# A change to a kernel

A Trainium2 kernel in Tile for eight cores. Each change is traced through the code before it is run; then its result is given, and at the end why.

## The inputs

From the reference program:

~~~python
kernel_name = 'mk_sandwich_d1_jaxref_r8_72153a'
~~~

The reference program's inputs, by name, type and shape, before any split over the cores:

~~~text
L0_attn_x: bfloat16 [2, 2048, 128]
L0_attn_wq: bfloat16 [128, 1024]
L0_attn_wk_down: bfloat16 [128, 64]
L0_attn_wv_down: bfloat16 [128, 64]
L0_attn_wk_up: bfloat16 [32, 128]
L0_attn_wv_up: bfloat16 [32, 128]
L0_attn_wo: bfloat16 [1024, 128]
L0_ffn_w1_w: bfloat16 [512, 128]
L0_ffn_w1_s: bfloat16 [512]
L0_ffn_w2_w: bfloat16 [512, 128]
L0_ffn_w2_s: bfloat16 [512]
L0_ffn_h1_w: bfloat16 [512, 512]
L0_ffn_h1_s: bfloat16 [512]
L0_ffn_h2_w: bfloat16 [512, 512]
L0_ffn_h2_s: bfloat16 [512]
L0_ffn_w3_w: bfloat16 [128, 512]
L0_ffn_w3_s: bfloat16 [128]
~~~

## The kernel

This version passes the check below.

~~~python
import numpy as np
import concourse.bass as bass
import concourse.tile as tile
from concourse import mybir
from concourse.libnrt import PhysicalAddress, get_dma_mask_from_physical, logical_to_physical_core_id
ACT = mybir.ActivationFunctionType
ALU = mybir.AluOpType
F32 = mybir.dt.float32
BF16 = mybir.dt.bfloat16
EPS = 1e-5
SCALE = 128.0 ** -0.5
def _mask(src, dst):
    return 0xFFFF if src == dst else get_dma_mask_from_physical(src, dst)
def _phys(arm, r):
    return logical_to_physical_core_id(arm.logical - arm.logical % 8 + r, arm.node_id_4)
def root_of(arm):
    dst = _phys(arm, 0)
    return PhysicalAddress.from_phys(dst, node_id=arm.node_id_4), _mask(_phys(arm, arm.logical % 8), dst)
def total_inc(arm):
    return sum(_mask(_phys(arm, r), _phys(arm, 0)).bit_count() for r in range(8))
def input_shard_spec():
    return {"L0_attn_x": ("core_a", None, None)}
def kernel(tc, ins, outs):
    nc = tc.nc
    V, S, G, PE = nc.vector, nc.scalar, nc.gpsimd, nc.tensor
    out = outs[0]
    x = ins["L0_attn_x"]
    import contextlib
    st = contextlib.ExitStack()
    with st:
        cp = st.enter_context(tc.sbuf_pool(name="const", bufs=1))
        wk = st.enter_context(tc.sbuf_pool(name="work", bufs=2))
        pp = st.enter_context(tc.sbuf_pool(name="probs", bufs=4))
        ps_stack = contextlib.ExitStack()
        ps_v = st.enter_context(tc.psum_pool(name="ps_v", bufs=1))
        ps_m = st.enter_context(tc.psum_pool(name="ps_m", bufs=3))
        ps_s = ps_stack.enter_context(tc.psum_pool(name="ps_s", bufs=2))
        def const(shape, dt, name):
            return cp.tile(shape, dt, name=name)
        def misc(shape, dt):
            return ps_m.tile(shape, dt, name="misc", tag="misc")
        x_sb = [const([128, 4, 128], BF16, f"x{j}") for j in range(4)]
        xv = x[0].rearrange("(j p c) d -> j p c d", j=4, p=128)
        wq_sb = const([128, 1024], BF16, "wq")
        wkd = const([128, 64], BF16, "wkd")
        wvd = const([128, 64], BF16, "wvd")
        wku = const([32, 128], BF16, "wku")
        wvu = const([32, 128], BF16, "wvu")
        wo_sb = const([128, 8, 128], BF16, "wo")
        nc.scalar.dma_start(out=wq_sb[:], in_=ins["L0_attn_wq"][:, :])
        nc.sync.dma_start(out=x_sb[0][:], in_=xv[0])
        nc.sync.dma_start(out=x_sb[1][:], in_=xv[1])
        nc.scalar.dma_start(out=wku[:], in_=ins["L0_attn_wk_up"][:, :])
        nc.sync.dma_start(out=wkd[:], in_=ins["L0_attn_wk_down"][:, :])
        nc.sync.dma_start(out=wvd[:], in_=ins["L0_attn_wv_down"][:, :])
        wn, sc = {}, {}
        for n in ("w1", "w2", "h1", "h2"):
            sc[n] = const([128, 4], BF16, f"{n}s")
            nc.sync.dma_start(out=sc[n][:], in_=ins[f"L0_ffn_{n}_s"].rearrange("(p t) -> p t", t=4))
        s3 = const([128, 1], BF16, "s3")
        nc.sync.dma_start(out=s3[:], in_=ins["L0_ffn_w3_s"].rearrange("(p t) -> p t", t=1))
        nc.sync.dma_start(out=x_sb[2][:], in_=xv[2])
        nc.sync.dma_start(out=x_sb[3][:], in_=xv[3])
        nc.sync.dma_start(out=wvu[:], in_=ins["L0_attn_wv_up"][:, :])
        nc.sync.dma_start(out=wo_sb[:], in_=ins["L0_attn_wo"].rearrange("(h e) d -> e h d", e=128))
        for n in ("w1", "w2", "h1", "h2"):
            src = ins[f"L0_ffn_{n}_w"]
            wn[n] = const([128, 4, src.shape[1]], BF16, f"{n}n")
            nc.sync.dma_start(out=wn[n][:], in_=src.rearrange("(p t) i -> p t i", t=4))
        w3n = const([128, 512], BF16, "w3n")
        nc.sync.dma_start(out=w3n[:], in_=ins["L0_ffn_w3_w"][:, :])
        order = tc.manual_schedule(engines={mybir.EngineType.PE, mybir.EngineType.Activation,
                                            mybir.EngineType.DVE, mybir.EngineType.Pool})
        order.__enter__()
        cpe = PE.snap(PE.partition_id() % 4, min_val=0, max_val=3)
        heat_ps = ps_v.tile([128, 512], F32, name="pv")
        def heat(k, n=512):
            for _ in range(k):
                PE.matmul(heat_ps[:, 0:n].rearrange("p (a q) -> p a q", q=128), lhsT=ident[:],
                          rhs=ident[:, None, :].to_broadcast([128, n // 128, 128]), start=True, stop=True)
        ident = const([128, 128], BF16, "ident")
        nhalf = const([128, 4], F32, "nhalf")
        epst = const([128, 1], F32, "epst")
        wk4 = const([128, 2, 2, 32], BF16, "wk4")
        wqk = const([128, 4, 2, 2, 32], BF16, "wqk")
        warm = const([128, 2], F32, "warm")
        KT = [const([128, 512], BF16, f"KT{j}") for j in range(4)]
        QT = [const([128, 4, 128], BF16, f"QT{j}") for j in range(4)]
        VL = [const([128, 4, 2, 33], BF16, f"VL{j}") for j in range(4)]
        dg = [[const([128, 2, 4, 128], BF16, f"dg{a}{t}") for t in range(4)] for a in range(2)]
        mask4 = const([128, 4, 32], BF16, "mask4")
        mask = const([128, 32], BF16, "mask")
        gat = const([128, 4, 8, 128], BF16, "gat")
        res = const([128, 4, 128], BF16, "res")
        V.memset(ident[:], 1.0)
        V.memset(epst[:], EPS)
        S.activation(warm[:, 0:1], epst[:], ACT.Sqrt)
        G.affine_select(out=ident[:], in_=ident[:], compare_op=ALU.is_equal, fill=0.0,
                        base=0, pattern=[[-1, 128]], channel_multiplier=1)
        V.memset(mask4[:], 1.0)
        V.memset(nhalf[:], -0.5)
        V.memset(wk4[:], 0.0)
        for t in range(1, 4):
            V.memset(dg[0][t][:, :, :, 0:32 * t], 0.0)
        cidx = V.snap(V.partition_id() % 4, min_val=0, max_val=3)
        def late_consts():
            G.memset(wqk[:].bitcast(F32), 0.0)
            for j in range(4):
                G.memset(VL[j][:, :, :, 32:33], 1.0)
            for cp_ in range(4):
                blk = mask4[32 * cp_:32 * cp_ + 32]
                G.affine_select(out=blk, in_=blk, compare_op=ALU.is_ge, fill=0.0,
                                base=-cp_, pattern=[[1, 4], [4, 32]], channel_multiplier=-4)
        def late_memsets():
            for t in range(1, 4):
                V.memset(dg[1][t][:, :, :, 0:32 * t], 0.0)
        def gat_memset(j):
            G.memset(gat[:, j].bitcast(F32), 0.0)
        wkuT = const([128, 32], BF16, "wkuT")
        wqT = const([128, 8, 128], BF16, "wqT")
        def wq_trans(hh):
            t = misc([128, 4, 128], BF16)
            for h in range(4):
                PE.transpose(t[:, h, :], wq_sb[:, (4 * hh + h) * 128:(4 * hh + h + 1) * 128], ident[:])
            S.copy(wqT[:, 4 * hh:4 * hh + 4, :], t[:])
        def wku_trans():
            t = misc([128, 512], BF16)
            PE.transpose(t[:, 0:32], wku[:], ident[0:32, 0:32])
            V.tensor_copy(wkuT[:], t[:, 0:32])
        def wqk_mm():
            t = misc([128, 2, 4, 32], F32)
            for h in range(8):
                PE.matmul(t[:, h // 4, h % 4, :], lhsT=wqT[:, h, :], rhs=wkuT[:], start=True, stop=True)
            S.copy(wqk[:, :, :, 0, :], t[:].rearrange("p g r l -> p r g l"))
        wvuT = const([128, 32], BF16, "wvuT")
        wvo = const([128, 2, 128], BF16, "wvo")
        def prep_wvo():
            t = misc([128, 512], BF16)
            PE.transpose(t[:, 0:32], wvu[:], ident[0:32, 0:32])
            V.tensor_copy(wvuT[:], t[:, 0:32])
            yield
            t = misc([128, 2, 128], F32)
            for h in range(8):
                g, r = h // 4, h % 4
                PE.matmul(t[32 * r:32 * r + 32, g, :], lhsT=wvuT[:], rhs=wo_sb[:, h, :], start=True, stop=True)
            m = wk.tile([128, 2], F32, name="wvom")
            V.tensor_reduce(m[:], t[:], axis=mybir.AxisListType.X, op=ALU.add)
            V.tensor_scalar(m[:], m[:], -1.0 / 128, None, op0=ALU.mult)
            for g in range(2):
                V.tensor_scalar(wvo[:, g, :], t[:, g, :], m[:, g:g + 1], None, op0=ALU.add)
            yield
        wT = {n: const([128, 4, 128], BF16, f"{n}T") for n in ("w1", "w2", "w3")}
        for n in ("h1", "h2"):
            wT[n] = const([128, 4, 4, 128], BF16, f"{n}T")
        def prep_ffn(n):
            if n == "w3":
                dgm = const([128, 128], BF16, "dg_w3")
                G.tensor_tensor(dgm[:], ident[:], s3[:].to_broadcast([128, 128]), op=ALU.mult)
                cen = const([128, 128], BF16, "cen_w3")
                G.memset(cen[:], -1.0 / 128)
                G.tensor_tensor(cen[:], cen[:], s3[:].to_broadcast([128, 128]), op=ALU.mult)
                yield
                t = misc([128, 4, 128], F32)
                wv = w3n[:].rearrange("d (p t) -> d t p", t=4)
                for ti in range(4):
                    PE.matmul(t[:, ti, :], lhsT=wv[:, ti, :], rhs=dgm[:], start=True, stop=False)
                    PE.matmul(t[:, ti, :], lhsT=wv[:, ti, :], rhs=cen[:], start=False, stop=True)
                V.tensor_copy(wT[n][:], t[:])
                yield
                return
            dgm = const([128, 4, 128], BF16, f"dg_{n}")
            if n == "w2":
                s = const([128, 4], BF16, "w2sh")
                G.tensor_scalar(s[:], sc[n][:], 0.5, None, op0=ALU.mult)
            else:
                s = sc[n]
            for t in range(4):
                G.tensor_tensor(dgm[:, t, :], ident[:], s[:, t:t + 1].to_broadcast([128, 128]), op=ALU.mult)
            yield
            if n in ("w1", "w2"):
                t = misc([128, 4, 128], F32)
                for to in range(4):
                    PE.matmul(t[:, to, :], lhsT=wn[n][:, to, :], rhs=dgm[:, to, :], start=True, stop=True)
                V.tensor_copy(wT[n][:], t[:])
                yield
            else:
                for ti in range(4):
                    t = misc([128, 4, 128], F32)
                    for to in range(4):
                        wv = wn[n][:, to, :].rearrange("o (p t) -> o t p", t=4)
                        PE.matmul(t[:, to, :], lhsT=wv[:, ti, :], rhs=dgm[:, to, :], start=True, stop=True)
                    V.tensor_copy(wT[n][:, ti], t[:])
                    yield
        def rstd_of(var_ap, n, nm):
            r = wk.tile([128, n], F32, name=f"r_{nm}")
            e = wk.tile([128, n], F32, name=f"e_{nm}")
            V.tensor_scalar(e[:], var_ap, EPS, None, op0=ALU.add)
            G.tensor_tensor(r[:], e[:], nhalf[:, 0:n], op=ALU.pow)
            return r
        st0 = [const([128, 4, 6], F32, f"stt{j}") for j in range(4)]
        mv0 = [const([128, 4, 2], F32, f"mv0{j}") for j in range(4)]
        r0 = [const([128, 4], F32, f"r0{j}") for j in range(4)]
        xns = [const([128, 4, 128], BF16, f"xn{j}") for j in range(4)]
        xnTs = [const([128, 4, 4, 32], BF16, f"xnT{j}") for j in range(4)]
        def bn(j, cs):
            for c in cs:
                V.bn_stats(st0[j][:, c, :], x_sb[j][:, c, :])
        def aggr(j):
            for c in range(4):
                V.bn_aggr(mv0[j][:, c, :], st0[j][:, c, :])
        def sqrt_rstd(j):
            S.activation(r0[j][:], mv0[j][:, :, 1], ACT.Sqrt, bias=epst[:, 0:1])
        def norm(j):
            for c in range(4):
                V.tensor_scalar(xns[j][:, c, :], x_sb[j][:, c, :], mv0[j][:, c, 0:1], r0[j][:, c:c + 1],
                                op0=ALU.subtract, op1=ALU.mult)
        def trans(j):
            tp = misc([128, 4, 128], BF16)
            for c in range(4):
                PE.transpose(tp[:, c, :], xns[j][:, c, :], ident[:])
            V.tensor_copy(xnTs[j][:], tp[:].rearrange("d c (t p) -> d t c p", t=4))
        def kproj(j):
            kp = misc([128, 512], F32)
            PE.matmul(kp[:], lhsT=wk4[:].rearrange("p a b l -> p (a b l)"),
                      rhs=xnTs[j][:].rearrange("d t c p -> d (t c p)"), start=True, stop=True)
            return kp
        def qproj(j, split=False):
            qp = misc([128, 4, 128], F32)
            qb = misc([128, 4, 128], F32) if split else qp
            for r_ in range(4):
                PE.matmul((qp if r_ < 2 else qb)[:, r_, :].rearrange("p (t i) -> p t i", t=4),
                          lhsT=wqk[:, r_].rearrange("p a b l -> p (a b l)"),
                          rhs=xnTs[j][:, :, bass.ds(cpe, 1), :].rearrange("d t o p -> d t (o p)"),
                          start=True, stop=True)
            if split:
                S.copy(QT[j][:, 2:4], qb[:, 2:4])
                V.tensor_copy(QT[j][:, 0:2], qp[:, 0:2])
            else:
                V.tensor_copy(QT[j][:], qp[:])
        def vproj(j):
            vp = misc([128, 4, 2, 32], F32)
            for t in range(4):
                PE.matmul(vp[:, t].rearrange("k g l -> k (g l)"), lhsT=xnTs[j][:, t].rearrange("d c p -> d (c p)"),
                          rhs=wvd[:], start=True, stop=True)
            V.tensor_copy(VL[j][:, :, :, 0:32], vp[:])
        def kfull(j):
            kp = kproj(j)
            V.tensor_copy(KT[j][:], kp[:])
        def stats0(j):
            bn(j, range(4))
            aggr(j)
            e = wk.tile([128, 4], F32, name="e_ln0")
            V.tensor_scalar(e[:], mv0[j][:, :, 1], EPS, None, op0=ALU.add)
            G.tensor_tensor(r0[j][:], e[:], nhalf[:], op=ALU.pow)
        x2s = [const([128, 128], F32, f"x2_{j}") for j in range(4)]
        xfT = [const([128, 128], BF16, f"xfT{j}") for j in range(4)]
        def stats(src, nm):
            s6 = wk.tile([128, 6], F32, name="s6")
            mv = wk.tile([128, 2], F32, name=f"mv{nm}")
            V.bn_stats(s6[:], src)
            V.bn_aggr(mv[:], s6[:])
            return mv, rstd_of(mv[:, 1:2], 1, nm)
        def post(j):
            on = ons[j]
            tp = misc([128, 2, 128], BF16)
            for g in range(2):
                PE.transpose(tp[:, g, :], on[:, 4 * g:4 * g + 4, :].rearrange("q r l -> q (r l)"), ident[:])
            onT = wk.tile([128, 2, 128], BF16, name="onT")
            V.tensor_copy(onT[:], tp[:])
            yield
            yield
            ap_ = misc([128, 128], F32)
            for g in range(2):
                PE.matmul(ap_[:], lhsT=onT[:, g, :], rhs=wvo[:, g, :], start=(g == 0), stop=(g == 1))
            _, r = stats(ap_[:], "ln1")
            yield
            yield
            V.scalar_tensor_tensor(x2s[j][:], ap_[:], r[:, 0:1],
                                   x_sb[j][:, bass.ds(cidx, 1), :].rearrange("p o d -> p (o d)"),
                                   op0=ALU.mult, op1=ALU.add)
            mv, r = stats(x2s[j][:], "ln2")
            yield
            yield
            xf = wk.tile([128, 128], BF16, name="xf")
            V.tensor_scalar(xf[:], x2s[j][:], mv[:, 0:1], r[:, 0:1], op0=ALU.subtract, op1=ALU.mult)
            yield
            yield
            tp = misc([128, 128], BF16)
            PE.transpose(tp[:], xf[:], ident[:])
            V.tensor_copy(xfT[j][:], tp[:])
            yield
        hA = [const([128, 4, 128], BF16, f"hA{j}") for j in range(4)]
        def ffn1(j):
            pa = misc([128, 4, 128], F32)
            for t in range(4):
                PE.matmul(pa[:, t, :], lhsT=wT["w1"][:, t, :], rhs=xfT[j][:], start=True, stop=True)
            yield
            pb = misc([128, 4, 128], F32)
            for t in range(4):
                PE.matmul(pb[:, t, :], lhsT=wT["w2"][:, t, :], rhs=xfT[j][:], start=True, stop=True)
            th = wk.tile([128, 4, 128], F32, name="th")
            S.activation(th[:], pa[:], ACT.Tanh, scale=0.5)
            u = wk.tile([128, 4, 128], F32, name="u")
            V.scalar_tensor_tensor(u[:], th[:], 1.0, pa[:], op0=ALU.add, op1=ALU.mult)
            V.tensor_tensor(hA[j][:], u[:], pb[:], op=ALU.mult)
            yield
        tail_pool = []
        def big():
            return tail_pool[0].tile([128, 4, 128], F32, name="big")
        hG = {}
        def hid_mm(n, j, src, ph):
            for to in range(4):
                for ti in range(4):
                    PE.matmul(ph[:, to, :], lhsT=wT[n][:, ti, to, :], rhs=src[:, ti, :],
                              start=(ti == 0), stop=(ti == 3))
        def hid_gelu(n, j, ph):
            hG[n, j] = wk.tile([128, 4, 128], BF16, name=f"g{n}")
            S.activation(hG[n, j][:], ph[:], ACT.Gelu)
        def out_mm(j):
            pf = misc([128, 128], F32)
            for ti in range(4):
                PE.matmul(pf[:], lhsT=hG["h2", j][:, ti, :], rhs=wT["w3"][:, ti, :], start=(ti == 0), stop=(ti == 3))
            return pf
        def out_stats(pf):
            return stats(pf[:], "ln3")[1]
        def out_res(j, pf, r):
            V.scalar_tensor_tensor(res[:, j, :], pf[:], r[:, 0:1], x2s[j][:], op0=ALU.mult, op1=ALU.add)
        def hid_split(n, src):
            pa, pb = big(), big()
            ph = [pa[:, 0, :], pa[:, 1, :], pb[:, 0, :], pb[:, 1, :]]
            def mm(to, ti):
                PE.matmul(ph[to], lhsT=wT[n][:, ti, to, :], rhs=src[:, ti, :],
                          start=(ti == 0 and to % 2 == 0), stop=(ti == 3), skip_group_check=True)
            for ti in range(2):
                for to in range(4):
                    mm(to, ti)
            for to in range(4):
                for ti in range(2, 4):
                    mm(to, ti)
            g = const([128, 4, 128], BF16, f"last{n}")
            S.activation(g[:, 0:2], pa[:, 0:2], ACT.Gelu)
            S.activation(g[:, 2:4], pb[:, 0:2], ACT.Gelu)
            return g
        steps = []
        for j in range(4):
            dt = [(j, j, t, True) for t in range(4)]
            ot = [(j, k, t, False) for k in range(j) for t in range(4)]
            seq = ot[:4] + [e for p in zip(dt, ot[4:8]) for e in p] + ot[8:] if j > 1 else ot + dt
            steps += [(*e, i == 0, i == len(seq) - 1) for i, e in enumerate(seq)]
        N = len(steps)
        sps, Ps, pvs, ons = {}, {}, {}, {}
        def emit_s(n):
            j, jk, t, diag, first, last = steps[n]
            q0 = 32 * t if diag else 0
            w = 4 * (128 - q0)
            sps[n] = ps_s.tile([128, 2, 512], F32, name="sps")
            for g in range(2):
                PE.matmul(sps[n][:, g, 0:w], lhsT=KT[jk][64 * g:64 * g + 64, t * 128:(t + 1) * 128],
                          rhs=QT[j][64 * g:64 * g + 64, :, q0:128], start=True, stop=True)
        def emit_exp(n):
            j, jk, t, diag, first, last = steps[n]
            q0 = 32 * t if diag else 0
            w = 4 * (128 - q0)
            P = dg[j % 2][t] if diag else pp.tile([128, 2, 4, 128], BF16, name="P")
            Ps[n] = P
            S.activation(P[:, :, :, q0:128], sps[n][:, :, 0:w].rearrange("k g (r q) -> k g r q", r=4),
                         ACT.Exp, scale=SCALE)
            if diag:
                pm = P[:, :, :, q0:q0 + 32].rearrange("k g r q -> k (g r) q")
                G.tensor_tensor(pm, pm, mask[:, None, :].to_broadcast([128, 8, 32]), op=ALU.mult)
        def emit_pv(n):
            j, jk, t, diag, first, last = steps[n]
            if first:
                pvs[j] = ps_v.tile([128, 512], F32, name="pv")
            pvt = pvs[j]
            pv = pvt[:, 0:264].rearrange("p (h e) -> p h e", h=8)
            for h in range(8):
                g, r = h // 4, h % 4
                PE.matmul(pv[:, h, :], lhsT=Ps[n][:, g, r, :], rhs=VL[jk][:, t, g, :],
                          start=(first and h == 0), stop=last, skip_group_check=True)
            PE.matmul(pvt[:, 264:392], lhsT=ident[:], rhs=ident[:], start=False, stop=True, skip_group_check=True)
            if last:
                rc = wk.tile([128, 8], F32, name="rc")
                V.reciprocal(rc[:], pv[:, :, 32])
                on = const([128, 8, 32], BF16, f"on{j}")
                V.tensor_tensor(on[:], pv[:, :, 0:32], rc[:, :, None].to_broadcast([128, 8, 32]), op=ALU.mult)
                ons[j] = on
        def run(g):
            for _ in g:
                pass
        def chain(*gs):
            for g in gs:
                yield from g
        def call(f, *a):
            f(*a)
            yield
        def blanks(k):
            for _ in range(k):
                yield
        def U(f, *a):
            return lambda: f(*a)
        def dve_rstd(j):
            e = wk.tile([128, 4], F32, name="e_ln0")
            V.tensor_scalar(e[:], mv0[j][:, :, 1], EPS, None, op0=ALU.add)
            G.tensor_tensor(r0[j][:], e[:], nhalf[:], op=ALU.pow)
        wvo_g = prep_wvo()
        wg = {n: prep_ffn(n) for n in ("w1", "w2", "h1", "h2", "w3")}
        late_consts()
        heat(6)
        bn(0, range(4))
        aggr(0)
        sqrt_rstd(0)
        wq_trans(0)
        bn(1, [0])
        V.reciprocal(r0[0][:], r0[0][:])
        V.tensor_copy(wk4[:, :, 0, :], wkd[:].rearrange("p (g l) -> p g l", g=2))
        next(wg["w1"])
        wq_trans(1)
        wku_trans()
        norm(0)
        heat(1)
        wqk_mm()
        S.activation(warm[:, 1:2], epst[:], ACT.Exp)
        bn(1, [1, 2])
        trans(0)
        heat(1)
        bn(1, [3])
        aggr(1)
        dve_rstd(1)
        kp = kproj(0)
        V.tensor_copy(KT[0][:, 0:256], kp[:, 0:256])
        qproj(0, True)
        S.copy(KT[0][:, 256:512], kp[:, 256:512])
        next(wg["w2"])
        heat(1)
        emit_s(0)
        emit_s(1)
        vproj(0)
        V.tensor_copy(mask[:], mask4[:, bass.ds(cidx, 1), :].rearrange("p o q -> p (o q)"))
        norm(1)
        heat(2)
        trans(1)
        heat(1)
        W = lambda n: U(next, wg[n])
        post_g, ffn_g = {}, {}
        units = {n: [] for n in range(48)}
        def at(n, *fs):
            units[n] += fs
        def chain_at(g, start, gaps):
            n = start
            for gp in gaps:
                at(n, U(next, g))
                n += gp
        at(1, U(qproj, 1, True))
        at(2, U(kfull, 1))
        at(3, U(vproj, 1), U(stats0, 2))
        at(4, U(next, wvo_g), U(late_memsets))
        at(5, U(norm, 2))
        at(6, U(next, wvo_g), W("h1"))
        at(7, U(trans, 2))
        at(8, U(stats0, 3))
        at(9, U(qproj, 2))
        at(10, U(kfull, 2))
        at(11, U(vproj, 2), U(norm, 3))
        at(12, W("w1"), W("h2"))
        at(13, W("w2"))
        at(14, U(trans, 3))
        at(16, U(qproj, 3))
        at(17, U(kfull, 3))
        at(18, U(vproj, 3))
        for i, n in enumerate((19, 20, 21, 22)):
            at(n, W("h1"))
            at(n + 7, W("h2"))
        at(24, W("w3"))
        at(31, W("w3"))
        for i in range(4):
            at(25 + i, U(gat_memset, i))
        pending = []
        lat = {}
        for n in range(N):
            emit_exp(n)
            if n + 2 < N:
                emit_s(n + 2)
            while pending and n >= pending[0] + (2 if steps[pending[0]][3] else 1):
                m = pending.pop(0)
                emit_pv(m)
                if steps[m][5]:
                    j = steps[m][0]
                    lat[j] = chain(blanks(1), post(j), ffn1(j))
            pending.append(n)
            for j in list(lat):
                if next(lat[j], "end") == "end":
                    del lat[j]
            for f in units[n]:
                f()
        while lat:
            for j in list(lat):
                if next(lat[j], "end") == "end":
                    del lat[j]
        ph = {}
        for j in range(2):
            ph[j] = misc([128, 4, 128], F32)
            hid_mm("h1", j, hA[j], ph[j])
        for m in pending:
            emit_pv(m)
        ps_stack.close()
        with tc.collective(replica_groups=[list(range(8))], shared_outs=[gat[:]], sems=4) as cc:
            tail_pool.append(st.enter_context(tc.psum_pool(name="ps_t", bufs=4)))
            p3 = post(3)
            hid_gelu("h1", 0, ph[0])
            hid_gelu("h1", 1, ph[1])
            ph[2] = big()
            hid_mm("h1", 2, hA[2], ph[2])
            next(p3)
            hid_gelu("h1", 2, ph[2])
            for i in range(2):
                next(p3)
            q = {}
            for j in range(2):
                q[j] = big()
                hid_mm("h2", j, hG["h1", j], q[j])
                hid_gelu("h2", j, q[j])
            pf, r3 = {}, {}
            for i in range(2):
                next(p3)
            pf[0] = out_mm(0)
            for i in range(2):
                next(p3)
            r3[0] = out_stats(pf[0])
            run(p3)
            pa = big()
            for t in range(4):
                PE.matmul(pa[:, t, :], lhsT=wT["w1"][:, t, :], rhs=xfT[3][:], start=True, stop=True)
            pb = big()
            for t in range(4):
                PE.matmul(pb[:, t, :], lhsT=wT["w2"][:, t, :], rhs=xfT[3][:], start=True, stop=True)
            th = wk.tile([128, 4, 128], F32, name="th")
            u = wk.tile([128, 4, 128], F32, name="u")
            for i in range(2):
                hs = slice(2 * i, 2 * i + 2)
                S.activation(th[:, hs], pa[:, hs], ACT.Tanh, scale=0.5)
            for i in range(2):
                hs = slice(2 * i, 2 * i + 2)
                V.scalar_tensor_tensor(u[:, hs], th[:, hs], 1.0, pa[:, hs], op0=ALU.add, op1=ALU.mult)
                V.tensor_tensor(hA[3][:, hs], u[:, hs], pb[:, hs], op=ALU.mult)
            out_res(0, pf[0], r3[0])
            q[2] = big()
            hid_mm("h2", 2, hG["h1", 2], q[2])
            hid_gelu("h2", 2, q[2])
            pf[1] = out_mm(1)
            r3[1] = out_stats(pf[1])
            g1 = hid_split("h1", hA[3])
            pf[2] = out_mm(2)
            out_res(1, pf[1], r3[1])
            r3[2] = out_stats(pf[2])
            hG["h2", 3] = hid_split("h2", g1)
            out_res(2, pf[2], r3[2])
            pf[3] = out_mm(3)
            r3[3] = out_stats(pf[3])
            out_res(3, pf[3], r3[3])
            order.__exit__(None, None, None)
            for j in range(4):
                for arm in tc.SwitchCoreId([mybir.EngineType.Pool]):
                    rank = arm.logical % 8
                    root, emask = root_of(arm)
                    cc.remote_dma(gat[:, j, rank, :], res[:, j, :], remote_sem=cc.sems[j],
                                  pid=root.pnc, routing_id=root.rid, dma_engine_mask=emask)
                    if rank == 0:
                        cc.wait_inc(cc.sems[j], total_inc(arm), acquire=[gat[:, j]])
            for j in range(4):
                nc.sync.dma_start(
                    out=out.rearrange("b (j i c) d -> j i b (c d)", j=4, i=128)[j],
                    in_=gat[:, j].rearrange("i (b c) d -> i b (c d)", b=2))
~~~

## The check

Each version is built for the chip and then run in the instruction-level simulator with its race detector on. The run must end, and the outputs must be finite and agree with the reference within bounds. A version can fail by a data race, a semaphore race, a deadlock, NaN or inf, wrong values, a read of memory that it has not written, or a refusal by the build. The simulator fills memory that was never written with NaN and refuses most reads of bytes that still belong to an earlier tile. Tile gives a tile its slot at its first write; tiles of one tag take their slots in the order in which the code first writes them, while other ready work may be reordered; a deadlock over slots is found when the kernel is built.

## Change 1, to the kernel above

~~~diff
--- before.py
+++ after.py
@@ -30,7 +30,7 @@
     with st:
         cp = st.enter_context(tc.sbuf_pool(name="const", bufs=1))
         wk = st.enter_context(tc.sbuf_pool(name="work", bufs=2))
-        pp = st.enter_context(tc.sbuf_pool(name="probs", bufs=4))
+        pp = st.enter_context(tc.sbuf_pool(name="probs", bufs=6))
         ps_stack = contextlib.ExitStack()
         ps_v = st.enter_context(tc.psum_pool(name="ps_v", bufs=1))
         ps_m = st.enter_context(tc.psum_pool(name="ps_m", bufs=3))
@@ -113,7 +113,7 @@
                                 base=-cp_, pattern=[[1, 4], [4, 32]], channel_multiplier=-4)
         def late_memsets():
             for t in range(1, 4):
-                V.memset(dg[1][t][:, :, :, 0:32 * t], 0.0)
+                G.memset(dg[1][t][:].bitcast(F32)[:, :, :, 0:16 * t], 0.0)
         def gat_memset(j):
             G.memset(gat[:, j].bitcast(F32), 0.0)
         wkuT = const([128, 32], BF16, "wkuT")
@@ -137,12 +137,14 @@
         def prep_wvo():
             t = misc([128, 512], BF16)
             PE.transpose(t[:, 0:32], wvu[:], ident[0:32, 0:32])
+            yield
             V.tensor_copy(wvuT[:], t[:, 0:32])
             yield
             t = misc([128, 2, 128], F32)
             for h in range(8):
                 g, r = h // 4, h % 4
                 PE.matmul(t[32 * r:32 * r + 32, g, :], lhsT=wvuT[:], rhs=wo_sb[:, h, :], start=True, stop=True)
+            yield
             m = wk.tile([128, 2], F32, name="wvom")
             V.tensor_reduce(m[:], t[:], axis=mybir.AxisListType.X, op=ALU.add)
             V.tensor_scalar(m[:], m[:], -1.0 / 128, None, op0=ALU.mult)
@@ -152,35 +154,36 @@
         wT = {n: const([128, 4, 128], BF16, f"{n}T") for n in ("w1", "w2", "w3")}
         for n in ("h1", "h2"):
             wT[n] = const([128, 4, 4, 128], BF16, f"{n}T")
+        dgw = {n: const([128, 4, 128], BF16, f"dg_{n}") for n in ("w1", "w2", "h1", "h2")}
+        dgw["w3"] = const([128, 128], BF16, "dg_w3")
+        cen = const([128, 128], BF16, "cen_w3")
+        w2sh = const([128, 4], BF16, "w2sh")
+        def diag(n, ts=range(4)):
+            if n == "w3":
+                G.tensor_tensor(dgw[n][:], ident[:], s3[:].to_broadcast([128, 128]), op=ALU.mult)
+                G.memset(cen[:], -1.0 / 128)
+                G.tensor_tensor(cen[:], cen[:], s3[:].to_broadcast([128, 128]), op=ALU.mult)
+                return
+            if n == "w2" and 0 in ts:
+                G.tensor_scalar(w2sh[:], sc[n][:], 0.5, None, op0=ALU.mult)
+            sv = w2sh if n == "w2" else sc[n]
+            for t in ts:
+                G.tensor_tensor(dgw[n][:, t, :], ident[:], sv[:, t:t + 1].to_broadcast([128, 128]), op=ALU.mult)
         def prep_ffn(n):
             if n == "w3":
-                dgm = const([128, 128], BF16, "dg_w3")
-                G.tensor_tensor(dgm[:], ident[:], s3[:].to_broadcast([128, 128]), op=ALU.mult)
-                cen = const([128, 128], BF16, "cen_w3")
-                G.memset(cen[:], -1.0 / 128)
-                G.tensor_tensor(cen[:], cen[:], s3[:].to_broadcast([128, 128]), op=ALU.mult)
-                yield
                 t = misc([128, 4, 128], F32)
                 wv = w3n[:].rearrange("d (p t) -> d t p", t=4)
                 for ti in range(4):
-                    PE.matmul(t[:, ti, :], lhsT=wv[:, ti, :], rhs=dgm[:], start=True, stop=False)
+                    PE.matmul(t[:, ti, :], lhsT=wv[:, ti, :], rhs=dgw[n][:], start=True, stop=False)
                     PE.matmul(t[:, ti, :], lhsT=wv[:, ti, :], rhs=cen[:], start=False, stop=True)
+                yield
                 V.tensor_copy(wT[n][:], t[:])
                 yield
-                return
-            dgm = const([128, 4, 128], BF16, f"dg_{n}")
-            if n == "w2":
-                s = const([128, 4], BF16, "w2sh")
-                G.tensor_scalar(s[:], sc[n][:], 0.5, None, op0=ALU.mult)
-            else:
-                s = sc[n]
-            for t in range(4):
-                G.tensor_tensor(dgm[:, t, :], ident[:], s[:, t:t + 1].to_broadcast([128, 128]), op=ALU.mult)
-            yield
-            if n in ("w1", "w2"):
+            elif n in ("w1", "w2"):
                 t = misc([128, 4, 128], F32)
                 for to in range(4):
-                    PE.matmul(t[:, to, :], lhsT=wn[n][:, to, :], rhs=dgm[:, to, :], start=True, stop=True)
+                    PE.matmul(t[:, to, :], lhsT=wn[n][:, to, :], rhs=dgw[n][:, to, :], start=True, stop=True)
+                yield
                 V.tensor_copy(wT[n][:], t[:])
                 yield
             else:
@@ -188,9 +191,10 @@
                     t = misc([128, 4, 128], F32)
                     for to in range(4):
                         wv = wn[n][:, to, :].rearrange("o (p t) -> o t p", t=4)
-                        PE.matmul(t[:, to, :], lhsT=wv[:, ti, :], rhs=dgm[:, to, :], start=True, stop=True)
+                        PE.matmul(t[:, to, :], lhsT=wv[:, ti, :], rhs=dgw[n][:, to, :], start=True, stop=True)
+                    yield
                     V.tensor_copy(wT[n][:, ti], t[:])
-                    yield
+                yield
         def rstd_of(var_ap, n, nm):
             r = wk.tile([128, n], F32, name=f"r_{nm}")
             e = wk.tile([128, n], F32, name=f"e_{nm}")
@@ -218,6 +222,8 @@
             tp = misc([128, 4, 128], BF16)
             for c in range(4):
                 PE.transpose(tp[:, c, :], xns[j][:, c, :], ident[:])
+            return tp
+        def put_xnT(j, tp):
             V.tensor_copy(xnTs[j][:], tp[:].rearrange("d c (t p) -> d t c p", t=4))
         def kproj(j):
             kp = misc([128, 512], F32)
@@ -232,7 +238,9 @@
                           lhsT=wqk[:, r_].rearrange("p a b l -> p (a b l)"),
                           rhs=xnTs[j][:, :, bass.ds(cpe, 1), :].rearrange("d t o p -> d t (o p)"),
                           start=True, stop=True)
-            if split:
+            return qp, qb
+        def put_qt(j, qp, qb):
+            if qp is not qb:
                 S.copy(QT[j][:, 2:4], qb[:, 2:4])
                 V.tensor_copy(QT[j][:, 0:2], qp[:, 0:2])
             else:
@@ -242,16 +250,36 @@
             for t in range(4):
                 PE.matmul(vp[:, t].rearrange("k g l -> k (g l)"), lhsT=xnTs[j][:, t].rearrange("d c p -> d (c p)"),
                           rhs=wvd[:], start=True, stop=True)
+            return vp
+        def put_vl(j, vp):
             V.tensor_copy(VL[j][:, :, :, 0:32], vp[:])
-        def kfull(j):
-            kp = kproj(j)
-            V.tensor_copy(KT[j][:], kp[:])
-        def stats0(j):
-            bn(j, range(4))
-            aggr(j)
+        def pool_rstd(j):
             e = wk.tile([128, 4], F32, name="e_ln0")
             V.tensor_scalar(e[:], mv0[j][:, :, 1], EPS, None, op0=ALU.add)
             G.tensor_tensor(r0[j][:], e[:], nhalf[:], op=ALU.pow)
+        def chunk_stats(j):
+            bn(j, range(4))
+            yield
+            aggr(j)
+            pool_rstd(j)
+            yield
+            yield
+            norm(j)
+        def chunk_proj(j):
+            tp = trans(j)
+            yield
+            put_xnT(j, tp)
+            yield
+            qq = qproj(j)
+            yield
+            put_qt(j, *qq)
+            kp = kproj(j)
+            yield
+            V.tensor_copy(KT[j][:], kp[:])
+            vp = vproj(j)
+            yield
+            put_vl(j, vp)
+            yield
         x2s = [const([128, 128], F32, f"x2_{j}") for j in range(4)]
         xfT = [const([128, 128], BF16, f"xfT{j}") for j in range(4)]
         def stats(src, nm):
@@ -265,28 +293,27 @@
             tp = misc([128, 2, 128], BF16)
             for g in range(2):
                 PE.transpose(tp[:, g, :], on[:, 4 * g:4 * g + 4, :].rearrange("q r l -> q (r l)"), ident[:])
+            yield
             onT = wk.tile([128, 2, 128], BF16, name="onT")
             V.tensor_copy(onT[:], tp[:])
-            yield
             yield
             ap_ = misc([128, 128], F32)
             for g in range(2):
                 PE.matmul(ap_[:], lhsT=onT[:, g, :], rhs=wvo[:, g, :], start=(g == 0), stop=(g == 1))
+            yield
             _, r = stats(ap_[:], "ln1")
-            yield
             yield
             V.scalar_tensor_tensor(x2s[j][:], ap_[:], r[:, 0:1],
                                    x_sb[j][:, bass.ds(cidx, 1), :].rearrange("p o d -> p (o d)"),
                                    op0=ALU.mult, op1=ALU.add)
             mv, r = stats(x2s[j][:], "ln2")
             yield
-            yield
             xf = wk.tile([128, 128], BF16, name="xf")
             V.tensor_scalar(xf[:], x2s[j][:], mv[:, 0:1], r[:, 0:1], op0=ALU.subtract, op1=ALU.mult)
             yield
-            yield
             tp = misc([128, 128], BF16)
             PE.transpose(tp[:], xf[:], ident[:])
+            yield
             V.tensor_copy(xfT[j][:], tp[:])
             yield
         hA = [const([128, 4, 128], BF16, f"hA{j}") for j in range(4)]
@@ -300,6 +327,7 @@
                 PE.matmul(pb[:, t, :], lhsT=wT["w2"][:, t, :], rhs=xfT[j][:], start=True, stop=True)
             th = wk.tile([128, 4, 128], F32, name="th")
             S.activation(th[:], pa[:], ACT.Tanh, scale=0.5)
+            yield
             u = wk.tile([128, 4, 128], F32, name="u")
             V.scalar_tensor_tensor(u[:], th[:], 1.0, pa[:], op0=ALU.add, op1=ALU.mult)
             V.tensor_tensor(hA[j][:], u[:], pb[:], op=ALU.mult)
@@ -399,14 +427,9 @@
                 yield
         def U(f, *a):
             return lambda: f(*a)
-        def dve_rstd(j):
-            e = wk.tile([128, 4], F32, name="e_ln0")
-            V.tensor_scalar(e[:], mv0[j][:, :, 1], EPS, None, op0=ALU.add)
-            G.tensor_tensor(r0[j][:], e[:], nhalf[:], op=ALU.pow)
-        wvo_g = prep_wvo()
-        wg = {n: prep_ffn(n) for n in ("w1", "w2", "h1", "h2", "w3")}
         late_consts()
-        heat(6)
+        late_memsets()
+        heat(2)
         bn(0, range(4))
         aggr(0)
         sqrt_rstd(0)
@@ -414,85 +437,77 @@
         bn(1, [0])
         V.reciprocal(r0[0][:], r0[0][:])
         V.tensor_copy(wk4[:, :, 0, :], wkd[:].rearrange("p (g l) -> p g l", g=2))
-        next(wg["w1"])
+        diag("w1")
         wq_trans(1)
         wku_trans()
         norm(0)
-        heat(1)
+        heat(1, 256)
         wqk_mm()
         S.activation(warm[:, 1:2], epst[:], ACT.Exp)
         bn(1, [1, 2])
-        trans(0)
-        heat(1)
+        tp = trans(0)
+        put_xnT(0, tp)
+        heat(1, 256)
         bn(1, [3])
+        kp = kproj(0)
         aggr(1)
-        dve_rstd(1)
-        kp = kproj(0)
         V.tensor_copy(KT[0][:, 0:256], kp[:, 0:256])
-        qproj(0, True)
+        qq = qproj(0, True)
+        put_qt(0, *qq)
         S.copy(KT[0][:, 256:512], kp[:, 256:512])
-        next(wg["w2"])
-        heat(1)
+        pool_rstd(1)
         emit_s(0)
         emit_s(1)
-        vproj(0)
+        vp = vproj(0)
+        put_vl(0, vp)
+        norm(1)
         V.tensor_copy(mask[:], mask4[:, bass.ds(cidx, 1), :].rearrange("p o q -> p (o q)"))
-        norm(1)
-        heat(2)
-        trans(1)
         heat(1)
-        W = lambda n: U(next, wg[n])
-        post_g, ffn_g = {}, {}
-        units = {n: [] for n in range(48)}
-        def at(n, *fs):
-            units[n] += fs
-        def chain_at(g, start, gaps):
-            n = start
-            for gp in gaps:
-                at(n, U(next, g))
-                n += gp
-        at(1, U(qproj, 1, True))
-        at(2, U(kfull, 1))
-        at(3, U(vproj, 1), U(stats0, 2))
-        at(4, U(next, wvo_g), U(late_memsets))
-        at(5, U(norm, 2))
-        at(6, U(next, wvo_g), W("h1"))
-        at(7, U(trans, 2))
-        at(8, U(stats0, 3))
-        at(9, U(qproj, 2))
-        at(10, U(kfull, 2))
-        at(11, U(vproj, 2), U(norm, 3))
-        at(12, W("w1"), W("h2"))
-        at(13, W("w2"))
-        at(14, U(trans, 3))
-        at(16, U(qproj, 3))
-        at(17, U(kfull, 3))
-        at(18, U(vproj, 3))
-        for i, n in enumerate((19, 20, 21, 22)):
-            at(n, W("h1"))
-            at(n + 7, W("h2"))
-        at(24, W("w3"))
-        at(31, W("w3"))
-        for i in range(4):
-            at(25 + i, U(gat_memset, i))
+        tp = trans(1)
+        put_xnT(1, tp)
+        heat(1)
+        def first_proj():
+            qq = qproj(1, True)
+            yield
+            put_qt(1, *qq)
+            kp = kproj(1)
+            yield
+            V.tensor_copy(KT[1][:], kp[:])
+            vp = vproj(1)
+            yield
+            put_vl(1, vp)
+        start = {n: [] for n in range(N)}
+        start[1] += [first_proj(), chunk_stats(2)]
+        start[4] += [prep_wvo(), call(diag, "w2")]
+        start[5] += [chunk_proj(2), call(diag, "h1", range(2))]
+        start[6] += [call(diag, "h1", range(2, 4))]
+        start[8] += [chunk_stats(3)]
+        start[9] += [prep_ffn("w1")]
+        start[11] += [prep_ffn("w2")]
+        start[12] += [chunk_proj(3), call(diag, "h2", range(2))]
+        start[13] += [call(diag, "h2", range(2, 4))]
+        start[18] += [prep_ffn("h1")]
+        start[20] += [call(diag, "w3")]
+        start[25] += [prep_ffn("h2")]
+        start[31] += [prep_ffn("w3")]
+        for j in range(4):
+            start[24 + j] += [call(gat_memset, j)]
         pending = []
-        lat = {}
+        active = []
         for n in range(N):
             emit_exp(n)
             if n + 2 < N:
                 emit_s(n + 2)
-            while pending and n >= pending[0] + (2 if steps[pending[0]][3] else 1):
+            while pending and n >= pending[0] + (2 if steps[pending[0]][3] or steps[pending[0]][4] else 1):
                 m = pending.pop(0)
                 emit_pv(m)
                 if steps[m][5]:
                     j = steps[m][0]
-                    lat[j] = chain(blanks(1), post(j), ffn1(j))
+                    active.insert(0, chain(blanks(1), post(j), ffn1(j)))
             pending.append(n)
-            for j in list(lat):
-                if next(lat[j], "end") == "end":
-                    del lat[j]
-            for f in units[n]:
-                f()
+            active += start[n]
+            active = [g for g in active if next(g, "end") != "end"]
+        lat = dict(enumerate(active))
         while lat:
             for j in list(lat):
                 if next(lat[j], "end") == "end":
@@ -513,19 +528,18 @@
             hid_mm("h1", 2, hA[2], ph[2])
             next(p3)
             hid_gelu("h1", 2, ph[2])
-            for i in range(2):
-                next(p3)
+            next(p3)
+            next(p3)
+            next(p3)
             q = {}
             for j in range(2):
                 q[j] = big()
                 hid_mm("h2", j, hG["h1", j], q[j])
                 hid_gelu("h2", j, q[j])
             pf, r3 = {}, {}
-            for i in range(2):
-                next(p3)
+            next(p3)
             pf[0] = out_mm(0)
-            for i in range(2):
-                next(p3)
+            next(p3)
             r3[0] = out_stats(pf[0])
             run(p3)
             pa = big()
~~~

### Trace

1. The diff, in order.
 - `probs` pool: 4 to 6 slots of [128,2,4,128] BF16, 2 KiB per partition each.
 - `late_memsets`: `dg[1][t]` cleared on Pool through an F32 view, and called before the loop.
 - `prep_wvo`, `prep_ffn`: a `yield` between PE work and evacuation. The Pool diagonals move to `diag`, into const tiles `dgw`, `cen`, `w2sh`.
 - `trans`, `qproj`, `vproj`: now return PSUM tiles of tag `misc` (3 slots). `put_xnT`, `put_qt`, `put_vl` evacuate them into `xnTs`, `QT`, `VL`.
 - New `chunk_stats`, `chunk_proj`; `stats0`, `kfull` and `dve_rstd` go, and `pool_rstd` replaces the rstd code.
 - `post`, `ffn1`: yields moved.
 - Prologue: fewer `heat` calls, reordered work, new `first_proj`, and the `start`/`active` scheduler in place of `units`.
 - `emit_pv` delay: 2 steps also for a `first` step.
 - Tail: different grouping of `next(p3)`.

2. Pool size: two more P slots cost 2·2·4·128·2 B = 4096 B per partition. Growth is small, so no sum is formed.

3. `G.memset(dg[1][t][:].bitcast(F32)[:, :, :, 0:16 * t], 0.0)`: the last dim of 128 BF16 becomes 64 F32, and 16t F32 covers BF16 columns 0 to 32t. These are the columns of the old line. The operand is SBUF, so the Trainium skill's PSUM page, which bars GpSimd from PSUM, is not touched. This closes.

4. `diag`: is each `dgw` written before it is read? `w1` is written in the prologue and read at trip 9. `w2` is written at trip 4 and read at trip 11. `h1` is written at trips 5 and 6 and read from trip 18, `h2` at 12 and 13 and read from 25, `w3` at 20 and read from 31. `w2sh` is written when `0 in ts`, before the four products. The kernel-level function `diag` is shadowed only inside `emit_s`, `emit_exp` and `emit_pv`, where the unpacked flag is local. All close.

5. The step table gives the loop its numbers. For j=0, `ot` is empty, so `seq` is four diagonal steps: n = 0..3. For j=1, `ot + dt` gives 4 + 4 steps: n = 4..11, and step 4 is `(1, 0, 0, False, ...)`. For j=2 the steps are 12..23, and for j=3 they are 24..39, so N = 40. The largest `start` key, 31, is in range.

6. Each trip runs in the order `emit_exp(n)`, `emit_s(n + 2)`, the `emit_pv` calls, `active += start[n]`, and then one `next` on every generator. Every read inside `emit_s(n + 2)` therefore comes before anything the generators write in trip n. When are the operands of each score step produced?

7. Prologue: `put_qt(0, *qq)` and both halves of `KT[0]` precede `emit_s(0)` and `emit_s(1)`. Trip 0 issues `emit_s(2)` and trip 1 issues `emit_s(3)`, both with j=0. These close.

8. Trip 1, after `emit_s(3)`: `start[1]` adds `first_proj()`. Its single `next` runs `qq = qproj(1, True)` and stops at the first `yield`. That leaves the two products in PSUM tiles `qp` and `qb`; `QT[1]` is untouched.

9. Trip 2 begins with `emit_exp(2)` and then `emit_s(4)`. Step 4 has j=1, jk=0, q0=0, so the matmul takes `rhs=QT[j][64 * g:64 * g + 64, :, q0:128]`, which is all of `QT[1]`. Only after that does the generator line resume `first_proj`, which runs `put_qt(1, *qq)` with `S.copy(QT[j][:, 2:4], qb[:, 2:4])` and `V.tensor_copy(QT[j][:, 0:2], qp[:, 0:2])`.

10. Does anything else write `QT[1]` earlier? `QT` is made by `const` without a memset. The only writers are the lines of `put_qt`, and the only call with j=1 is in `first_proj`. The prologue calls `put_qt` for chunk 0 alone. In the earlier version `at(1, U(qproj, 1, True))` ran matmuls and copies together in trip 1, so the copies preceded `emit_s(4)`. The new yield moves them one trip later.

11. Could the dependency tracking put the copy ahead of the matmul? The read is recorded when no write of that tile exists, so there is no read-after-write edge; the later copy can only be held behind the read. PE and the copying engines are also in the set given to `tc.manual_schedule`, in which PE meets `emit_s(4)` in the written order. The const tile has no slot or data at that read. Finding: the scores of step 4 read `QT[1]` before its first write, on all cores.

12. Remaining projections: `chunk_proj(2)` starts at trip 5, after `norm(2)` in trip 4, and does `put_qt` at trip 8. `emit_s(12)` runs in trip 10, so `QT[2]` is ready. `chunk_proj(3)` starts at 12 and does `put_qt` at 15, while `emit_s(24)` is in trip 22. `KT[1]` is copied in trip 3, and its first reader is `emit_s(8)` in trip 6. Only chunk 1 is late.

13. `post` for j=0: step 3 is popped at trip 5, the blank is taken there, and `ap_` reads `wvo` at trip 8. `prep_wvo` writes `wvo` in trip 7. `ffn1(0)` reads `wT["w1"]` at trip 14 and `wT["w2"]` at 15; they were copied at trips 10 and 12. These close.

14. The `misc` slots: can a fourth live tile make a cycle? At trip 16 the `post(1)` matmul into `ap_` comes first, while `pa`, `pb` of chunk 0 and `kp` of chunk 3 are live. The freeing instructions are the `u`/`hA` work and the `KT[3]` copy on VectorE, and in VectorE order nothing ahead of them in trip 16 needs `ap_`; its statistics come in trip 17. PE waits and is released. At trips 9, 14 and 15 the count at the end of the trip is three. No cycle is found at these trips.

15. Tail: `next(p3)` is taken 1 + 3 + 1 + 1 times, and `run(p3)` finishes the rest, so `xfT[3]` is written before the following `pa` matmuls. `lat = dict(enumerate(active))` drains all remaining generators. This closes.

16. Weighing: the fault of step 11 is fixed by the order of the code, does not depend on timing, and is met early, at the fifth score step. The slot pressure of step 14 yields at most a stall. The forecast is a read of memory that was never written. If the bytes were read without refusal they would be NaN fill and would surface as NaN, but the unwritten read itself is met first.

Verdict before the run: it reads memory that it has not written, or goes out of bounds (chance of passing: 3 in 100).

### Result

The version read memory that it had not written, or went out of bounds.

~~~text
concourse.bass_interp.WorkerFailure: Worker process crashed during simulation: 1 (exit code 1), 2 (exit code 1), 3 (exit code 1), 4 (exit code 1), 5 (exit code 1), 6 (exit code 1), 7 (exit code 1), 8 (exit code 1)
Worker 1 raised RuntimeError: Attempt to read data for sbuf tensor QT1_168 (id: 37) accessed memory that's uninitialized
(The other workers' errors are in this exception's `raised`, and on stderr.)
~~~

## Trying a fix

Steps 8 to 11 found this fault: `QT1_168` is `QT[1]`, read by `emit_s(4)` in trip 2 before `put_qt(1, *qq)`. A repair must put that copy in trip 1. Starting `first_proj` at trip 0 does so and keeps the new `yield`.

~~~diff
--- before.py
+++ after.py
@@ -478,5 +478,6 @@
             put_vl(1, vp)
         start = {n: [] for n in range(N)}
-        start[1] += [first_proj(), chunk_stats(2)]
+        start[0] += [first_proj()]
+        start[1] += [chunk_stats(2)]
         start[4] += [prep_wvo(), call(diag, "w2")]
         start[5] += [chunk_proj(2), call(diag, "h1", range(2))]
~~~

`xnTs[1]` is written before the loop, so `qproj(1, True)` can run in trip 0 and its copies in trip 1, before `emit_s(4)`. `KT[1]` and `VL[1]` follow in trips 2 and 3. At most two `misc` tiles of `first_proj` are live at once, of three slots, and later trips keep their counts. The remaining risk is a fault in the tail or the later trips that the early stop hid. Chance of passing: 88 in 100.

The patched version passed the check.

The patched version passed, which confirms the order of `put_qt(1, *qq)` and `emit_s(4)`; it was not run on a chip. The patch cures the fault and gives up no yield or other part of the change. "must put that copy in trip 1" is too strong: any place before `emit_s(4)` in the written order, and after the matmuls into `qp` and `qb`, gives the read its write. Dropping the first `yield` of `first_proj` would also put the copy in trip 1, but would give up that split.

## Why change 1 failed

The deciding rule is Tile's, applied to the order of the code: a producer must be written before its reader, since a read-after-write edge comes only from an earlier write. Before the change, `at(1, U(qproj, 1, True))` did matmuls and copies in one call. A chip would be harmed too (not run): by the code, step 4's scores would come from leftover SBUF bytes.

The trace in hindsight. The forecast was right. Steps 8 to 10 decided it. Recounted, 4 + 8 + 12 + 16 gives N = 40, and of the chunks only chunk 1 is late. In step 11, "has no slot or data at that read" follows, as to the slot, from the rule that a slot is given at the first write; the message bears out only the missing data. Its "on all cores" is supported by eight crashed workers, though only one worker's text is printed. The failed version was itself built and reached the simulator, so its build already settles the doubts of step 14 about `misc` slots.

To carry over. When a call that both computes and evacuates is split by a `yield`, recount for each chunk the trip in which the evacuation is written, and compare it with the trip of the first reader, including readers issued ahead such as `emit_s(n + 2)`.
